# A change to a kernel

A Trainium2 kernel in raw Bass. Each change is traced through the code before it is run; then its result is given, and at the end why.

## The inputs

From the reference program:

~~~python
kernel_name = 'mk_macaron_d1_jaxref_r8_7745a9'
~~~

The reference program's inputs, by name, type and shape:

~~~text
L0_attn_x: float32 [8, 1024, 128]
L0_attn_Wq: float32 [128, 128]
L0_attn_bq: float32 [128]
L0_attn_Wk: float32 [128, 128]
L0_attn_bk: float32 [128]
L0_attn_Wv: float32 [128, 128]
L0_attn_bv: float32 [128]
L0_attn_Wo: float32 [128, 128]
L0_attn_bo: float32 [128]
L0_ffn_wqkv: float32 [2, 128, 1536]
L0_ffn_q_scale: float32 [2, 64]
L0_ffn_k_scale: float32 [2, 64]
L0_ffn_wo: float32 [2, 512, 128]
L0_ffn_ln_g: float32 [2, 128]
L0_ffn_ln_b: float32 [2, 128]
L0_ffn_w1: float32 [2, 128, 682]
L0_ffn_b1: float32 [2, 682]
L0_ffn_w2: float32 [2, 341, 128]
L0_ffn_b2: float32 [2, 128]
~~~

## The kernel

This version passes the check below. Parts that the changes do not touch are left out, as marked.

~~~python
from contextlib import ExitStack
import numpy as np
import concourse.bass as bass
from concourse import mybir
F32 = mybir.dt.float32
BF16 = mybir.dt.bfloat16
ACT = mybir.ActivationFunctionType
ALU = mybir.AluOpType
AX_X = mybir.AxisListType.X
P = 128
HEADS, DH, WIN = 8, 64, 64
INNER = HEADS * DH
HALF = P // 2
DEPTH = 2
LAYERS = 2 * DEPTH
HID = int(P * 4 * 2 / 3)
HID_CHUNKS = [(c, min(P, HID - c)) for c in range(0, HID, P)]
GROUP = 4
# ... lines 19 to 25 stand in the diff
def rotary_tables(n):
    half = np.arange(0, DH, 2, dtype=np.float32)
    inv_freq = (1.0 / (10000.0 ** (half / DH).astype(np.float64))).astype(np.float32)
    t = np.arange(n, dtype=np.float32)
    freqs = (t[:, None] * inv_freq[None, :]).astype(np.float64)
    base = ((half + 0.4 * DH) / (1.4 * DH)).astype(np.float32)
# ... lines 32 to 38 stand in the diff
    return out.astype(np.float32)
def window_masks():
    i = np.arange(P)[:, None] % WIN
# ... lines 42 to 47 left out
        self.L, self.row, self.n, self.m = L, row, n, m
class Group:
    def __init__(self, L, row, n, pairs, i):
        self.L, self.row, self.n, self.pairs, self.i = L, row, n, pairs, i
# ... lines 52 to 54 left out
def wait(engine, semaphore, value):
    if value > 0:
        engine.wait_ge(semaphore, value)
def before(t, k, times=1):
    return times * (t.n + 1 - k)
def macaron(nc, x_in, wq_in, bq_in, wk_in, bk_in, wv_in, bv_in, wo_att_in, bo_in,
            wqkv_in, qs_in, ks_in, wo_in, lng_in, lnb_in, w1_in, b1_in, w2_in, b2_in,
            rot_in, mask_in, id_in, out):
    B, N, D = x_in.shape
    MT = N // P
    NT = B * MT
    NG = NT // GROUP
# ... lines 67 to 71 left out
    with ExitStack() as ctx:
        sb = lambda n, s, dt=F32: ctx.enter_context(nc.sbuf_tensor(n, s, dt))
        sem = lambda n: ctx.enter_context(nc.semaphore(n))
        X = sb("X", [P, NT, D])
        Y = sb("Y", [P, NT, D])
        ident = sb("ident", [P, P])
        neg_half = sb("neg_half", [P, 16])
        ones_row = sb("ones_row", [1, P])
        psum = ctx.enter_context(nc.psum_tensor("psum", [P, 8 * BANK], F32))
        def bank(i, lo=0, hi=BANK, rows=slice(0, P)):
            return psum[rows, i * BANK + lo:i * BANK + hi]
        wqkv = sb("wqkv", [P, 3 * INNER])
        wo = sb("wo", [P, INNER // P, P])
# ... lines 85 to 94 left out
        sin = sb("sin", [P, MT, 2, DH])
        mask = sb("mask", [P, 2, BANK], BF16)
        ident16 = sb("ident16", [P, P], BF16)
        windows16 = sb("windows16", [P, P], BF16)
# ... lines 99 to 114 stand in the diff
            sb(n, [P, MT]) for n in ("half_even", "half_diff", "half_diff_sq", "spread", "spread_eps"))
        mean, var_eps, rstd = (sb(n, [P, 2, MT]) for n in ("mean", "var_eps", "rstd"))
        hid2 = sb("hid2", [P, 2, GCOLS])
# ... lines 118 to 120 left out
        shared = sb("shared", [P, 10 * N])
        h = shared[:, 0:3 * N].rearrange("p (i m d) -> p i m d", i=3, m=MT)
# ... lines 123 to 135 stand in the diff
        xT = qk_cos[:]
# ... lines 137 to 155 left out
        (ident_in, consts_in, consts_done, wa_in, w1_in_sem, w2_in_sem, scales_in, b1_psum, tables_ready,
# ... lines 157 to 170 stand in the diff
         vo_ready, shift_ready, ones_done, g_scores, th_half_ready, th_full_ready, mix_ready, theta_ready,
         top_ready, bias_ready, g_probs_ready, pT_psum, pT_ready, out_psum, g_rsum_ready, g_o, x_ready) = map(
            sem, """w_in wt_psum wt_ready fold_psum fold_ready xT_psum xT_ready proj_psum proj_ready vo_psum
            vo_ready shift_ready ones_done g_scores th_half_ready th_full_ready mix_ready theta_ready
# ... lines 175 to 178 left out
        heads = lambda t: t.rearrange("p (h d) -> p h d", d=DH)
        def tile_at(L, row):
            return Tile(L, row, L * NT + row, row % MT) if 0 <= row < NT else None
        def group_at(L, row):
            return Group(L, row, L * NG + row, L * NP + row // 2, row % 2) if 0 <= row < NG else None
# ... lines 184 to 187 left out
        def fills(L, g):
            return over(L) and g - NG >= -4
# ... lines 190 to 212 left out
        def pair(L, g, c):
            k = 3 * (g - two_pairs_from(L)) + c
# ... lines 215 to 228 stand in the diff
                return None
# ... lines 230 to 234 left out
        def _(sp):
# ... lines 236 to 277 left out
            def load_global():
                sp.wait_ge(pv_ready, NT * DEPTH)
                for i, t in enumerate((wq_in, wk_in, wv_in, wo_att_in)):
                    sp.dma_start(w_att[:, i, :], t).then_inc(w_in, 16)
                for i, t in enumerate((bq_in, bk_in, bv_in)):
                    sp.dma_start(bias[:, i:i + 1], t.rearrange("(p o) -> p o", o=1)).then_inc(w_in, 16)
                sp.dma_start(bo, bo_in.rearrange("(o p) -> o p", o=1)).then_inc(w_in, 16)
            def store(b):
# ... lines 286 to 292 stand in the diff
                    sp.dma_start(vprev[0:WIN, t.m % 4], lo).then_inc(vprev_ready[t.m % 4], 16)
# ... lines 294 to 315 left out
            sp.dma_start(rot[:], rot_in.rearrange("t (m p) d -> p t m d", p=P)).then_inc(consts_in, 16)
# ... lines 317 to 319 left out
            sp.dma_start(mask32, mask_in.rearrange("t p c -> p t c")).then_inc(consts_in, 16)
# ... lines 321 to 327 stand in the diff
        @block.gpsimd
# ... lines 329 to 340 stand in the diff
                wait(pool, z_ready, 2 * GROUP * (pairs - 1))
                nc.gpsimd.tensor_tensor(rstd[:, pairs % 2, :], var_eps[:, pairs % 2, :], neg_half[:, 0:MT],
                                        ALU.pow).then_inc(rstd_ready, 1)
            def normalise(T, rows):
# ... lines 345 to 350 left out
                nc.gpsimd.tensor_tensor(ln_rstd[:, q:q + n], ln_rstd[:, q:q + n], neg_half[:, 0:n],
                                        ALU.pow).then_inc(ln_root, 1)
                pool.wait_ge(ln_root, len(units))
                for i, row in enumerate(rows):
                    nc.gpsimd.tensor_scalar(Y[:, row, :], X[:, row, :], ln_moments[:, q + i, 0:1],
# ... lines 356 to 364 stand in the diff
                    deviation(L, 0)
                if s == NT - 1:
                    deviation(L, 1)
            def halves(L, g):
# ... lines 369 to 388 left out
        @block.scalar
# ... lines 390 to 406 stand in the diff
                x = x_bank(t)
                nc.scalar.copy(hT[0:HALF, t.m * P:(t.m + 1) * P], bank(x, 0, P, slice(0, HALF))).then_inc(hT_ready, 1)
# ... lines 409 to 415 stand in the diff
                wait(act, v_psum, before(t, 0))
# ... lines 417 to 423 stand in the diff
                    act.wait_ge(probsT_psum, 2 * t.n + i + 1)
                    wait(act, pv_ready, before(t, 1))
                    nc.scalar.copy(probsT[:, cols], bank(6 + i)).then_inc(probsT_ready, 1)
            def rotated(t):
                wait(act, scores_ready, before(t, 2))
                if t.row == 0 and t.L == DEPTH:
                    act.wait_ge(out_psum, NT)
                act.wait_ge(qkT_psum, 2 * t.n + 1)
                src = bank(0).rearrange("p (c n) -> p c n", n=P)
                nc.scalar.copy(kT[:, (t.m + 1) % 4, :, 0:WIN], src[:, :, WIN:P]).then_inc(kT_ready, 1)
                nc.scalar.copy(kT[:, t.m % 4, :, WIN:KT], src).then_inc(kT_ready, 1)
                act.wait_ge(qkT_psum, 2 * t.n + 2)
                nc.scalar.copy(qT[:, t.m % 2].rearrange("p c n -> p (c n)"), bank(qT_bank(t))).then_inc(qT_ready, 1)
            def normal(t):
                act.wait_ge(zT_psum, t.n + 1)
                wait(act, ag_psum, 3 * t.n)
                nc.scalar.copy(zT, bank(7 if t.row else 0)).then_inc(zT_ready, 1)
            def gated(t, c):
                size = HID_CHUNKS[c][1]
                act.wait_ge(ag_psum, 3 * t.n + c + 1)
                wait(act, hid_ready, 3 * t.n + c - 2)
                if c == 0:
                    act.wait_ge(b1_ready, 2 * t.L + 2)
# ... lines 447 to 478 stand in the diff
                gated(t, 0)
                if new:
                    tokens(new)
# ... lines 482 to 485 left out
                if new:
                    squares(new, 1)
# ... lines 488 to 494 stand in the diff
                for kind, i in first_pieces(L, g):
# ... lines 496 to 511 left out
            def global_slot(k):
                if t := query_at(k - 1):
# ... lines 514 to 519 left out
                    nc.scalar.activation(g_probs[:, q, :], theta[:, q, :], ACT.Exp, bias=bias_top[:, q:q + 1],
                                         scale=0.1).then_inc(g_probs_ready, 1)
                if t := query_at(k + 1):
# ... lines 523 to 530 left out
                    nc.scalar.activation(th_half[:, t.m % 2, :], s, ACT.Tanh, bias=shift[:, t.par, t.m, 1:2],
                                         scale=0.5).then_inc(th_half_ready, 1)
# ... lines 533 to 547 left out
        def _(dve):
# ... lines 549 to 565 left out
            def gate_biases(L):
# ... lines 567 to 570 left out
                last = HID_CHUNKS[-1][1]
# ... lines 572 to 586 left out
            def maxima(t):
                for i in range(2):
                    s = bank(3 + i).rearrange("p (h k) -> p h k", k=P)
                    wait(dve, scores_ready, before(t, 0))
                    wait(dve, probs_ready, before(t, 1, 2))
# ... lines 592 to 617 stand in the diff
                wait(dve, sum_ready, before(t, 2))
                wait(dve, qkr_ready, before(t, 2))
# ... lines 620 to 625 left out
            def keys(t):
                dve.wait_ge(sq_ready, 2 * t.n + 2)
                cos_part(t, 1)
                wait(dve, floor_ready, before(t, 1))
                nc.vector.tensor_reduce(ssq[:], sq[:].rearrange("p (h d) -> p h d", d=DH), AX_X,
# ... lines 631 to 638 stand in the diff
            def statistics(L, p):
                pairs = L * NP + p
                hp, q = h[:, pairs % 3], pairs % 2
                dve.wait_ge(h_in[pairs % 3], 48 * (pairs // 3 + 1))
                for m in range(MT):
                    nc.vector.bn_stats(stats[:, m, :], hp[:, m, :]).then_inc(stats_ready, 1)
                dve.wait_ge(stats_ready, MT * (pairs + 1))
# ... lines 646 to 666 left out
            def product(t, c):
                size = HID_CHUNKS[c][1]
                dve.wait_ge(gate_ready, 3 * t.n + c + 1)
                wait(dve, mlp_ready, t.n - 1)
                nc.vector.scalar_tensor_tensor(
                    out=hid[c][0:size, t.i, :], in0=bank(pair(t.L, t.row, c)[0][0], rows=slice(0, size)),
                    scalar=b1g[0:size, 0, c:c + 1], in1=gate[c][0:size, :],
                    op0=ALU.add, op1=ALU.mult).then_inc(hid_ready, 1)
# ... lines 675 to 691 left out
            def residual(t):
                dve.wait_ge(mlp_ready, t.n + 1)
                y = Y[:, t.row * GROUP:(t.row + 1) * GROUP, :].rearrange("p m d -> p (m d)")
                nc.vector.tensor_tensor(y, bank(6), y, ALU.add).then_inc(y_ready, 1)
                if t.L % DEPTH == DEPTH - 1:
                    half_done(t)
            def local_slot(L, s):
# ... lines 699 to 720 stand in the diff
                    keys(t)
# ... lines 722 to 734 left out
                if s == NT - 2:
                    centre(group_at(L, 1))
                if s == NT - 1:
# ... lines 738 to 745 stand in the diff
                if u := group_at(L, g + 1):
                    centre(u)
                if u := group_at(L, g - 2):
# ... lines 749 to 842 left out
            nc.vector.memset(neg_half[:], -0.5).then_inc(consts_done, 1)
            nc.vector.memset(ones_row[:], 1.0).then_inc(consts_done, 1)
# ... lines 845 to 851 stand in the diff
            dve.wait_ge(ident_in, 16)
            nc.vector.tensor_copy(ident16[:], ident[:]).then_inc(consts_done, 1)
# ... lines 854 to 860 left out
            residual(group_at(LAYERS - 1, NG - 2))
            residual(group_at(LAYERS - 1, NG - 1))
        @block.tensor
# ... lines 864 to 872 stand in the diff
                        last = nc.tensor.matmul(bank(7, col, col + 1, slice(0, size)),
# ... lines 874 to 907 stand in the diff
                    last = nc.tensor.transpose(bank(7 if t.row else 0, k * P, (k + 1) * P), z[:, t.i, k, :], ident[:])
                last.then_inc(zT_psum, 1)
            def combine(t):
                if t.row == 0:
                    pe.wait_ge(w2_in_sem, 16 * 4 * (t.L + 1))
                pe.wait_ge(hid_ready, 3 * t.n + 3)
                if t.row:
                    pe.wait_ge(y_ready, t.n)
                for k in range(GROUP):
                    for c, (lo, size) in enumerate(HID_CHUNKS):
                        rows = size if c < NC - 1 else size + 1
                        last = nc.tensor.matmul(bank(6, k * P, (k + 1) * P),
                                                hid[c][0:rows, t.i, k * P:(k + 1) * P], w2[0:rows, c, :],
                                                start=(c == 0), stop=(c == NC - 1))
                last.then_inc(mlp_ready, 1)
# ... lines 923 to 929 stand in the diff
                    pe.wait_ge(pT_ready, 2 * NT)
                elif t.row == 0:
                    wait(pe, hid_ready, 3 * NG * t.L)
# ... lines 933 to 941 left out
                for hh in range(4):
                    for i in range(2):
# ... lines 944 to 948 left out
                        last = nc.tensor.matmul(bank(3 + i, hh * P, (hh + 1) * P, slice(WIN, P)), q[:, WIN:P],
                                                k[:, WIN:KT], start=False, stop=True, skip_group_check=True)
                last.then_inc(scores_ready, 1)
            def tokens_transpose(t):
                if t.L % DEPTH == 0:
# ... lines 954 to 963 stand in the diff
                    wait(pe, rot_ready, before(t, 1, 6))
                elif t.L == DEPTH:
                    pe.wait_ge(theta_ready, NT - 1)
# ... lines 967 to 997 stand in the diff
                    pe.wait_ge(wa_in, 32 * (t.L + 1))
                wait(pe, hT_ready, before(t, 0, 2))
                if i == 1:
# ... lines 1001 to 1008 stand in the diff
                    wait(pe, rot_ready, before(t, 1, 6))
                nc.tensor.matmul(bank(i), hT[:, t.m * P:(t.m + 1) * P], wqkv[:, i * INNER:(i + 1) * INNER],
# ... lines 1011 to 1052 stand in the diff
                if u := tile_at(t.L, t.row + 2):
                    pe.wait_ge(rot_ready, 6 * u.n + 3)
# ... lines 1055 to 1061 stand in the diff
                last.then_inc(qkT_psum, 1)
# ... lines 1063 to 1072 stand in the diff
                last.then_inc(qkT_psum, 1)
            def local_slot(L, s):
                tile = lambda d: tile_at(L, s + d)
                if s < 0:
                    if t := tile(4):
# ... lines 1078 to 1135 stand in the diff
                t = group_at(L, g)
                new = tile_at(L + 1, g - NG + 4) if fills(L, g) else None
# ... lines 1138 to 1144 left out
                if new:
                    project_qk(new, 0)
                gates(t, 2)
                if new:
# ... lines 1149 to 1155 stand in the diff
                combine(group_at(L, g - 1))
                if fills(L, g) and (u := tile_at(L + 1, g - NG + 2)):
                    keys_transpose(u)
                    queries_transpose(u)
            def prepare(n, kind, i):
                par, b = n % 2, piece_bank(n)
                if kind == "w" and i == 0:
                    pe.wait_ge(w_in, 16 * 8)
                    pe.wait_ge(hid_ready, 3 * (NG * (DEPTH - 1) + two_pairs_from(DEPTH - 1)))
                    for j in range(3):
                        last = nc.tensor.transpose(bank(0, j * P, (j + 1) * P), w_att[:, j, :], ident[:])
# ... lines 1167 to 1176 left out
                elif kind == "x":
# ... lines 1178 to 1184 left out
                    for m in range(4 * i, 4 * i + 4):
                        last = nc.tensor.transpose(bank(b, (m % 4) * P, (m % 4 + 1) * P), Y[:, MT * n + m, :], ident[:])
# ... lines 1187 to 1271 left out
~~~

## The check

Each version is built for the chip and then run in the instruction-level simulator with its race detector on. The run must end, and the outputs must be finite and agree with the reference within bounds. A version can fail by a data race, a semaphore race, a deadlock, NaN or inf, wrong values, a read of memory that it has not written, or a refusal by the build. The simulator fills memory that was never written with NaN and refuses most reads of bytes that still belong to an earlier tile.

## Change 1, to the kernel above

~~~diff
--- before.py
+++ after.py
@@ -19,7 +19,7 @@
 GCOLS = GROUP * P
 QK_SCALE = 8.0
 MASKED = -1e30
-HD1 = DH + 1
+NORM_SCALE = 256.0
 BANK = 512
 KT = WIN + P
 VU = P + 3
@@ -32,7 +32,7 @@
     power = (t - n // 2) / float(WIN // 2)
     scale = base[None, :].astype(np.float64) ** power[:, None].astype(np.float64)
     cos, sin = np.cos(freqs), np.sin(freqs)
-    q, k = QK_SCALE * scale, 1.0 / scale
+    q, k = NORM_SCALE * QK_SCALE * scale, NORM_SCALE / scale
     pair = lambda a, b: np.concatenate([a, b], axis=-1)
     out = np.stack([pair(cos * q, cos * q), pair(cos * k, cos * k),
                     pair(-sin * q, sin * q), pair(-sin * k, sin * k)])
@@ -99,16 +99,21 @@
         hT = sb("hT", [P, MT * P + 1])
         sq = sb("sq", [P, 2 * INNER])
         ssq = sb("ssq", [P, 16])
-        ssq_floor = sb("ssq_floor", [P, 16])
-        rnorm = sb("rnorm", [P, 16])
+        ssq_floor = sb("ssq_floor", [P, 2, 16])
+        least = sb("least", [P, 16])
+        log_ssq = sb("log_ssq", [P, 16])
+        rough = sb("rough", [P, 2, 16])
+        step = sb("step", [P, 3, 16])
+        rnorm = sb("rnorm", [P, 2, 16])
         qk_cos = sb("qk_cos", [P, 2, 2 * INNER])
         qk_sin = sb("qk_sin", [P, 2, 2 * INNER])
         qkr = sb("qkr", [P, 2 * INNER])
         qT = sb("qT", [P, 2, 4, P])
         kT = sb("kT", [P, 4, 4, KT])
-        v = sb("v", [P, 4, HEADS, HD1])
-        vprev = sb("vprev", [P, 4, HEADS, HD1])
+        v = sb("v", [P, 4, HEADS, DH])
+        vprev = sb("vprev", [P, 4, HEADS, DH])
         neg_max = sb("neg_max", [P, HEADS])
+        total_probs = sb("total_probs", [P, HEADS])
         rsum = sb("rsum", [P, HEADS])
         stats = sb("stats", [P, MT, 6])
         half_even, half_diff, half_diff_sq, spread, spread_eps = (
@@ -123,13 +128,12 @@
         z = shared[:, 3 * N:4 * N].rearrange("p (i k d) -> p i k d", i=2, k=GROUP)
         zT = shared[:, 4 * N:4 * N + GCOLS]
         gate2 = shared[:, 4 * N + GCOLS:5 * N]
-        o = shared[:, 5 * N:5 * N + INNER]
         oT = shared[:, 5 * N + INNER:6 * N]
         probsT = shared[:, 6 * N:7 * N]
-        probs = shared[:, 7 * N:8 * N]
+        probs = [shared[:, 7 * N:8 * N], shared[:, 9 * N:10 * N]]
         hid01 = shared[:, 8 * N:10 * N].rearrange("p (i c n) -> p i c n", i=2, c=2)
-        mask32 = probs.rearrange("p (t c) -> p t c", t=2)
-        gate = [probs[:, 0:GCOLS], probs[:, GCOLS:2 * GCOLS], gate2]
+        mask32 = probs[0].rearrange("p (t c) -> p t c", t=2)
+        gate = [probs[0][:, 0:GCOLS], probs[0][:, GCOLS:2 * GCOLS], gate2]
         hid = [hid01[:, :, 0, :], hid01[:, :, 1, :], hid2[:]]
         two = lambda lo: shared[:, lo * N:(lo + 2) * N].rearrange("p (i n) -> p i n", i=2)
         th_half, th_full, theta, g_probs, g_probsT = (two(2 * i) for i in range(5))
@@ -157,14 +161,14 @@
          w1g_ready, b1_ready, staged_T, hT_ready, qk_psum, v_psum, sq_ready, v_ready, ssq_ready, floor_ready,
          rnorm_ready, rot_ready, sum_ready, qkr_ready, qkT_psum, qT_ready, kT_ready,
          scores_ready, max_ready, probs_ready, probsT_psum, probsT_ready,
-         pv_ready, rsum_ready, o_ready, oT_psum, oT_ready, attn_ready, x1_ready,
+         pv_ready, total_ready, rsum_ready, share_ready, log_ready, rough_ready, step_ready, oT_ready, attn_ready, x1_ready,
          stats_ready, var_ready, eps_ready, rstd_ready, z_ready, zT_psum, zT_ready, ag_psum,
          gate_ready, hid_ready, mlp_ready, y_ready, half_ready, zero_row,
          ln_stat, ln_var, ln_eps, ln_root, ln_ready, stored) = map(sem, """ident_in consts_in consts_done wa_in
          w1_in_sem w2_in_sem scales_in b1_psum tables_ready w1g_ready b1_ready staged_T hT_ready qk_psum v_psum
          sq_ready v_ready ssq_ready floor_ready rnorm_ready rot_ready sum_ready qkr_ready
          qkT_psum qT_ready kT_ready scores_ready max_ready probs_ready probsT_psum probsT_ready
-         pv_ready rsum_ready o_ready oT_psum oT_ready attn_ready x1_ready stats_ready
+         pv_ready total_ready rsum_ready share_ready log_ready rough_ready step_ready oT_ready attn_ready x1_ready stats_ready
          var_ready eps_ready rstd_ready z_ready zT_psum zT_ready ag_psum gate_ready hid_ready
          mlp_ready y_ready half_ready zero_row ln_stat ln_var ln_eps ln_root ln_ready stored""".split())
         (w_in, wt_psum, wt_ready, fold_psum, fold_ready, xT_psum, xT_ready, proj_psum, proj_ready, vo_psum,
@@ -215,14 +219,16 @@
             if k >= 0:
                 return ((2, 3), (4, 5))[k % 2], 3 if k < 2 else 2
             if g == 0:
-                return ((0, 1), (4, 6), (0, 1))[c], None
+                return ((0, 1), (4, 3), (0, 1))[c], None
             return ((2, 3), (4, 5), (0, 1))[c], 3
         def x_bank(t):
             return 1 if t.L and t.row < 5 else 6
         def v_bank(t):
-            return 0 if t.L and t.row < 3 else 5
+            return 0 if t.L and t.row < 2 else 7
         def qT_bank(t):
             return 1 if t.L and t.row < 2 else 2
+        def refined(t):
+            return t.L * (NT - 4) + t.row - 4
         def norm_units(L, s):
             lo = 2 * (s + 4) + 6
             if L % DEPTH:
@@ -286,7 +292,7 @@
                 sp.wait_ge(half_ready, NG + 2 * (b + 1))
                 sp.dma_start(out_rows[b], X[:, b * MT:(b + 1) * MT, :]).then_inc(stored, 16)
             def local_slot(L, s):
-                if t := tile_at(L, s + 3):
+                if t := tile_at(L, s + 2):
                     wait(sp, v_ready, before(t, 0))
                     sp.dma_start(vprev[WIN:P, t.m % 4], v[0:WIN, t.m % 4]).then_inc(vprev_ready[t.m % 4], 16)
                     lo = v[WIN:P, (t.m - 1) % 4] if t.m else v[0:WIN, 0]
@@ -321,7 +327,6 @@
             load_gates(0)
             for b in range(2, B):
                 load_rows(b)
-            sp.wait_ge(consts_done, 3)
             program(local_slot, mlp_slot, global_slot)
             store(B - 1)
             sp.wait_ge(stored, 16 * B)
@@ -329,12 +334,32 @@
         def _(pool):
             def root(t):
                 wait(pool, floor_ready, before(t, 0))
-                wait(pool, qkr_ready, before(t, 1))
-                nc.gpsimd.tensor_tensor(rnorm[:], ssq_floor[:], neg_half[:], ALU.pow).then_inc(rnorm_ready, 1)
+                wait(pool, qkr_ready, before(t, 2))
+                nc.gpsimd.tensor_tensor(rnorm[:, t.m % 2, :], ssq_floor[:, t.m % 2, :], neg_half[:],
+                                        ALU.pow).then_inc(rnorm_ready, 1)
+            def refine(t):
+                i, r = refined(t), rough[:, t.m % 2, :]
+                pool.wait_ge(rough_ready, i + 1)
+                nc.gpsimd.tensor_tensor(step[:, 0, :], r, r, ALU.mult).then_inc(step_ready, 1)
+                pool.wait_ge(step_ready, 3 * i + 1)
+                nc.gpsimd.tensor_tensor(step[:, 1, :], step[:, 0, :], ssq_floor[:, t.m % 2, :],
+                                        ALU.mult).then_inc(step_ready, 1)
+                pool.wait_ge(step_ready, 3 * i + 2)
+                nc.gpsimd.tensor_scalar(step[:, 2, :], step[:, 1, :], -0.5, 1.5, ALU.mult,
+                                        ALU.add).then_inc(step_ready, 1)
+                pool.wait_ge(step_ready, 3 * i + 3)
+                wait(pool, qkr_ready, before(t, 2))
+                nc.gpsimd.tensor_tensor(rnorm[:, t.m % 2, :], r, step[:, 2, :], ALU.mult).then_inc(rnorm_ready, 1)
             def total(t):
                 wait(pool, rot_ready, before(t, 0, 6))
                 both = qk_cos[:, t.m % 2, :]
                 nc.gpsimd.tensor_tensor(both, both, qk_sin[:, t.m % 2, :], ALU.add).then_inc(sum_ready, 1)
+            def shares(t):
+                wait(pool, rsum_ready, before(t, 0))
+                for i in range(2):
+                    part = probs[t.m % 2][:, i * BANK:(i + 1) * BANK].rearrange("p (h k) -> p h k", k=P)
+                    nc.gpsimd.tensor_tensor(part, part, rsum[:, 4 * i:4 * i + 4].unsqueeze(2).to_broadcast([P, 4, P]),
+                                            ALU.mult).then_inc(share_ready, 1)
             def deviation(L, p):
                 pairs = L * NP + p
                 wait(pool, eps_ready, pairs + 1)
@@ -356,9 +381,14 @@
                                             ln_rstd[:, q + i:q + i + 1], ALU.subtract, ALU.mult).then_inc(ln_ready, 1)
             units = []
             def local_slot(L, s):
-                if t := tile_at(L, s + 4):
+                if s < 0 and (t := tile_at(L, s + 4)):
                     root(t)
                     total(t)
+                if s >= 1 and (t := tile_at(L, s + 3)):
+                    total(t)
+                    refine(t)
+                if t := tile_at(L, s):
+                    shares(t)
                 if rows := norm_units(L, s):
                     normalise(2 * NT * (L // DEPTH) + rows[0], rows)
                 if s == NT - 3:
@@ -390,17 +420,26 @@
         def _(act):
             def exponents(t, i):
                 act.wait_ge(max_ready, 2 * t.n + i + 1)
-                wait(act, probsT_psum, before(t, 1, 2))
+                wait(act, probsT_psum, before(t, 2, 2))
                 if t.row == 0 and t.L == DEPTH:
                     act.wait_ge(out_psum, NT)
                 for c in range(4 * i, 4 * i + 4):
-                    last = nc.scalar.activation(probs[:, c * P:(c + 1) * P], bank(3 + i, (c % 4) * P, (c % 4 + 1) * P),
+                    last = nc.scalar.activation(probs[t.m % 2][:, c * P:(c + 1) * P],
+                                                bank(3 + i, (c % 4) * P, (c % 4 + 1) * P),
                                                 ACT.Exp, bias=neg_max[:, c:c + 1])
                 last.then_inc(probs_ready, 1)
             def squares(t, i):
                 act.wait_ge(qk_psum, 2 * t.n + i + 1)
                 wait(act, ssq_ready, before(t, 1))
-                nc.scalar.activation(sq[:, i * INNER:(i + 1) * INNER], bank(i), ACT.Square).then_inc(sq_ready, 1)
+                nc.scalar.activation(sq[:, i * INNER:(i + 1) * INNER], bank(i), ACT.Square,
+                                     scale=NORM_SCALE).then_inc(sq_ready, 1)
+            def rough_root(t):
+                i = refined(t)
+                wait(act, floor_ready, before(t, 0))
+                nc.scalar.activation(log_ssq[:], ssq_floor[:, t.m % 2, :], ACT.Ln).then_inc(log_ready, 1)
+                act.wait_ge(log_ready, i + 1)
+                wait(act, rnorm_ready, before(t, 2))
+                nc.scalar.activation(rough[:, t.m % 2, :], log_ssq[:], ACT.Exp, scale=-0.5).then_inc(rough_ready, 1)
             def tokens(t):
                 wait(act, staged_T, before(t, 0))
                 wait(act, v_psum, before(t, MT - 1))
@@ -409,7 +448,7 @@
                 nc.scalar.copy(hT[HALF:P, t.m * P + 1:(t.m + 1) * P + 1],
                                bank(x, 0, P, slice(HALF, P))).then_inc(hT_ready, 1)
             def outputs(t):
-                wait(act, oT_psum, before(t, 0))
+                wait(act, pv_ready, before(t, 0))
                 wait(act, attn_ready, before(t, 1))
                 nc.scalar.copy(oT, bank(5)).then_inc(oT_ready, 1)
             def values(t):
@@ -417,7 +456,7 @@
                 wait(act, pv_ready, before(t, 4))
                 if u := tile_at(t.L, t.row - 3):
                     act.wait_ge(vprev_ready[u.m % 4], 32 * (u.n // 4 + 1))
-                nc.scalar.copy(v[:, t.m % 4, :, 0:DH], heads(bank(v_bank(t)))).then_inc(v_ready, 1)
+                nc.scalar.copy(v[:, t.m % 4], heads(bank(v_bank(t)))).then_inc(v_ready, 1)
             def weights(t):
                 for i in range(2):
                     cols = slice(i * BANK, (i + 1) * BANK)
@@ -447,32 +486,39 @@
                 nc.scalar.activation(gate[c][0:size, :], bank(pair(t.L, t.row, c)[0][1], rows=slice(0, size)),
                                      ACT.Gelu, bias=b1g[0:size, 1, c:c + 1]).then_inc(gate_ready, 1)
             def local_slot(L, s):
+                if s == 0:
+                    nc.scalar.preload_act_table_set("natural_log_exp_and_others")
+                if s <= 0 and (t := tile_at(L, s + 4)):
+                    tokens(t)
+                if s >= 0 and (t := tile_at(L, s + 2)):
+                    values(t)
                 if t := tile_at(L, s + 4):
-                    tokens(t)
-                if t := tile_at(L, s - 2):
-                    outputs(t)
+                    squares(t, 0)
+                if t := tile_at(L, s):
+                    exponents(t, 0)
+                    exponents(t, 1)
                 if s == NT:
                     gated(group_at(L, 0), 0)
                     gated(group_at(L, 0), 1)
+                if t := tile_at(L, s - 1):
+                    weights(t)
+                if s >= 0 and (t := tile_at(L, s + 5)):
+                    tokens(t)
+                if t := tile_at(L, s + 4):
+                    squares(t, 1)
+                if s < 0 and (t := tile_at(L, s + 2)):
+                    values(t)
+                if t := tile_at(L, s + 2):
+                    rotated(t)
+                if t := tile_at(L, s - 1):
+                    outputs(t)
+                if s >= 1 and (t := tile_at(L, s + 3)):
+                    rough_root(t)
+                if s == NT - 2:
+                    normal(group_at(L, 0))
                 if s == NT + 1:
                     gated(group_at(L, 0), 2)
                     normal(group_at(L, 1))
-                if t := tile_at(L, s):
-                    exponents(t, 0)
-                if t := tile_at(L, s + 4):
-                    squares(t, 0)
-                if t := tile_at(L, s):
-                    exponents(t, 1)
-                if t := tile_at(L, s + 3):
-                    values(t)
-                if t := tile_at(L, s + 4):
-                    squares(t, 1)
-                if t := tile_at(L, s):
-                    weights(t)
-                if t := tile_at(L, s + 2):
-                    rotated(t)
-                if s == NT - 2:
-                    normal(group_at(L, 0))
             def mlp_slot(L, g):
                 t = group_at(L, g)
                 new = tile_at(L + 1, g - NG + 4) if fills(L, g) else None
@@ -488,7 +534,7 @@
                 if u := group_at(L, g + 1):
                     normal(u)
                 if fills(L, g):
-                    if u := tile_at(L + 1, g - NG + 3):
+                    if u := tile_at(L + 1, g - NG + 2):
                         values(u)
                     if u := tile_at(L + 1, g - NG + 2):
                         rotated(u)
@@ -592,26 +638,20 @@
                     nc.vector.tensor_reduce(neg_max[:, 4 * i:4 * i + 4], s, AX_X, ALU.max,
                                             negate=True).then_inc(max_ready, 1)
             def sums(t):
-                wait(dve, pv_ready, before(t, 0))
-                wait(dve, o_ready, before(t, 1, 2))
-                for i, bk in enumerate((7, 2)):
-                    pv = bank(bk, 0, 4 * HD1).rearrange("p (h d) -> p h d", d=HD1)
-                    nc.vector.reciprocal(rsum[:, 4 * i:4 * i + 4], pv[:, :, DH]).then_inc(rsum_ready, 1)
-            def shares(t):
-                dve.wait_ge(rsum_ready, 2 * t.n + 2)
-                wait(dve, oT_psum, before(t, 1))
-                for i, bk in enumerate((7, 2)):
-                    pv = bank(bk, 0, 4 * HD1).rearrange("p (h d) -> p h d", d=HD1)
-                    nc.vector.tensor_tensor(
-                        heads(o)[:, 4 * i:4 * i + 4, :], pv[:, :, 0:DH],
-                        rsum[:, 4 * i:4 * i + 4].unsqueeze(2).to_broadcast([P, 4, DH]),
-                        ALU.mult).then_inc(o_ready, 1)
+                for i in range(2):
+                    part = probs[t.m % 2][:, i * BANK:(i + 1) * BANK].rearrange("p (h k) -> p h k", k=P)
+                    dve.wait_ge(probs_ready, 2 * t.n + i + 1)
+                    nc.vector.tensor_reduce(total_probs[:, 4 * i:4 * i + 4], part, AX_X, ALU.add).then_inc(total_ready, 1)
+            def inverse_sums(t):
+                dve.wait_ge(total_ready, 2 * t.n + 2)
+                wait(dve, share_ready, before(t, 1, 2))
+                nc.vector.reciprocal(rsum[:], total_probs[:]).then_inc(rsum_ready, 1)
             def norms(t):
                 wait(dve, rnorm_ready, before(t, 0))
                 wait(dve, sum_ready, before(t, 0))
                 wait(dve, qkT_psum, before(t, 1, 2))
                 nc.vector.tensor_tensor(heads(qkr[:]), heads(qk_cos[:, t.m % 2, :]),
-                                        rnorm[:].unsqueeze(2).to_broadcast([P, 16, DH]),
+                                        rnorm[:, t.m % 2, :].unsqueeze(2).to_broadcast([P, 16, DH]),
                                         ALU.mult).then_inc(qkr_ready, 1)
             def queries(t):
                 dve.wait_ge(sq_ready, 2 * t.n + 1)
@@ -631,8 +671,8 @@
                                         ALU.add).then_inc(ssq_ready, 1)
                 sin_part(t, 1)
                 wait(dve, ssq_ready, before(t, 0))
-                wait(dve, rnorm_ready, before(t, 1))
-                nc.vector.tensor_scalar_max(ssq_floor[:], ssq[:], 1e-24).then_inc(floor_ready, 1)
+                wait(dve, rnorm_ready, before(t, 2))
+                nc.vector.tensor_tensor(ssq_floor[:, t.m % 2, :], ssq[:], least[:], ALU.max).then_inc(floor_ready, 1)
             def add_heads(t):
                 wait(dve, attn_ready, before(t, 0))
                 nc.vector.tensor_tensor(Y[:, t.row, :], bank(3, 0, P), Y[:, t.row, :], ALU.add).then_inc(x1_ready, 1)
@@ -699,22 +739,20 @@
                 if s == 0 and L % DEPTH:
                     residual(group_at(L - 1, NG - 2))
                     residual(group_at(L - 1, NG - 1))
-                if s == NT + 1:
-                    product(group_at(L, 0), 1)
                 if t := tile_at(L, s):
                     maxima(t)
-                if t := tile_at(L, s - 1):
-                    sums(t)
                 if s == NT - 2:
                     centre(group_at(L, 0))
                 if t := tile_at(L, s + 2):
                     norms(t)
-                if t := tile_at(L, s - 1):
-                    shares(t)
                 if t := tile_at(L, s + 4):
                     queries(t)
-                if t := tile_at(L, s - 2):
+                if t := tile_at(L, s):
+                    sums(t)
+                if s <= NT and (t := tile_at(L, s - 2)):
                     add_heads(t)
+                if t := tile_at(L, s):
+                    inverse_sums(t)
                 if s == 0:
                     gate_biases(L)
                 if t := tile_at(L, s + 4):
@@ -738,8 +776,10 @@
                     statistics(L, 1)
                 if s == NT:
                     product(group_at(L, 0), 0)
+                    product(group_at(L, 0), 1)
                 if s == NT + 1:
                     product(group_at(L, 0), 2)
+                    add_heads(tile_at(L, s - 2))
             def mlp_slot(L, g):
                 t = group_at(L, g)
                 new = tile_at(L + 1, g - NG + 4) if fills(L, g) else None
@@ -845,7 +885,7 @@
             dve.wait_ge(loaded[0], 16)
             for lo in (0, 2, 4):
                 moments(lo, range(lo, lo + 2))
-            nc.vector.memset(v[:, :, :, DH:HD1], 1.0).then_inc(consts_done, 1)
+            nc.vector.memset(least[:], NORM_SCALE ** 2 * 1e-24).then_inc(consts_done, 1)
             nc.vector.memset(hT[HALF:P, 0:1], 0.0).then_inc(consts_done, 1)
             nc.vector.memset(h[0:1, :, 0, HALF:P], 0.0).then_inc(consts_done, 1)
             nc.vector.memset(hid2[:], 1.0).then_inc(consts_done, 1)
@@ -864,9 +904,7 @@
         def _(pe):
             def gate_offsets(L):
                 pe.wait_ge(w1_in_sem, 16 * 9 * (L + 1))
-                wait(pe, zT_ready, NG * L)
-                if L == DEPTH:
-                    pe.wait_ge(vo_ready, 3 * B)
+                pe.wait_ge(v_ready, L * NT + 3)
                 for half in range(2):
                     for c, (lo, size) in enumerate(HID_CHUNKS):
                         col = half * 3 + c
@@ -874,34 +912,39 @@
                                                 w1[:, half * HID + lo:half * HID + lo + size], lnb[:, 0:1],
                                                 start=True, stop=True)
                 last.then_inc(b1_psum, 1)
-            def gates(t, c):
+            def gates(t, c, halves=(0, 1)):
                 banks, lag = pair(t.L, t.row, c)
                 lo, size = HID_CHUNKS[c]
                 if c == 0:
                     pe.wait_ge(zT_ready, t.n + 1)
-                if t.row == 0 and c == 0:
+                if 0 not in halves:
+                    pass
+                elif t.row == 0 and c == 0:
                     pe.wait_ge(w1g_ready, t.L + 1)
                     pe.wait_ge(rot_ready, 6 * NT * (t.L + 1))
                 elif t.row == 0 and c == 1:
                     pe.wait_ge(probs_ready, 2 * NT * (t.L + 1))
-                    pe.wait_ge(probsT_ready, 2 * NT * (t.L + 1) - 1)
                 elif t.row == 0:
                     pe.wait_ge(hid_ready, 3 * t.n + 1)
+                elif t.row == 1 and c == 0:
+                    pe.wait_ge(hid_ready, 3 * (t.n - 1) + 2)
+                    pe.wait_ge(x1_ready, NT * (t.L + 1))
                 else:
                     pe.wait_ge(hid_ready, 3 * t.n + c + 1 - lag)
-                if t.row == 1 and c == 0:
-                    pe.wait_ge(x1_ready, NT * (t.L + 1))
-                for half in range(2):
+                if t.row == 1 and c == 1:
+                    pe.wait_ge(oT_ready, NT * (t.L + 1))
+                for half in halves:
                     last = nc.tensor.matmul(bank(banks[half], rows=slice(0, size)),
                                             w1g[:, half * HID + lo:half * HID + lo + size], zT,
                                             start=True, stop=True)
-                last.then_inc(ag_psum, 1)
+                if 1 in halves:
+                    last.then_inc(ag_psum, 1)
             def normal_transpose(t):
                 pe.wait_ge(z_ready, GROUP * (t.n + 1))
                 if t.row == 0:
                     pe.wait_ge(kT_ready, 2 * NT * (t.L + 1))
                 elif t.row == 1:
-                    pe.wait_ge(o_ready, 2 * NT * (t.L + 1))
+                    pe.wait_ge(probsT_ready, 2 * NT * (t.L + 1))
                 else:
                     pe.wait_ge(zT_ready, t.n)
                 for k in range(GROUP):
@@ -923,7 +966,6 @@
             def scores(t):
                 wait(pe, qT_ready, before(t, 0))
                 wait(pe, kT_ready, before(t, 0, 2))
-                wait(pe, x1_ready, before(t, 3))
                 wait(pe, probs_ready, before(t, 1, 2))
                 if t.row == 0 and t.L == DEPTH:
                     pe.wait_ge(theta_ready, NT)
@@ -954,10 +996,14 @@
                     pe.wait_ge(ln_ready, 2 * NT * (t.L // DEPTH) + t.row + 1)
                 else:
                     pe.wait_ge(y_ready, (t.L - 1) * NG + t.row // GROUP + 1)
-                if x_bank(t) == 6 and t.row < 5:
+                if x_bank(t) == 6 and t.row < 6:
                     wait(pe, hT_ready, before(t, 1, 2))
+                    if t.L == DEPTH and t.row == 5:
+                        pe.wait_ge(g_o, NT)
+                    elif t.row == 5:
+                        wait(pe, y_ready, NG * t.L)
                 elif x_bank(t) == 6:
-                    wait(pe, probsT_ready, 2 * (t.n - 5) + 1)
+                    wait(pe, probsT_ready, 2 * (t.n - 6) + 1)
                 elif u := tile_at(t.L, t.row - 3):
                     wait(pe, qT_ready, before(u, 0))
                 elif t.row:
@@ -967,31 +1013,18 @@
                 else:
                     wait(pe, hid_ready, 3 * (t.L * NG - 4))
                 nc.tensor.transpose(bank(x_bank(t), 0, P), Y[:, t.row, :], ident[:]).then_inc(staged_T, 1)
-            def heads_transpose(t):
-                wait(pe, o_ready, before(t, 0, 2))
-                if u := tile_at(t.L, t.row + 4):
-                    wait(pe, v_ready, before(u, 0))
-                else:
-                    wait(pe, oT_ready, before(t, 1))
-                for c in range(INNER // P):
-                    last = nc.tensor.transpose(bank(5, c * P, (c + 1) * P), o[:, c * P:(c + 1) * P], ident[:])
-                last.then_inc(oT_psum, 1)
             def weigh_values(t):
                 pe.wait_ge(vprev_ready[t.m % 4], 32 * (t.n // 4 + 1))
-                if u := tile_at(t.L, t.row + 2):
-                    wait(pe, qT_ready, before(u, 0))
-                wait(pe, o_ready, before(t, 1, 2))
+                wait(pe, oT_ready, before(t, 1))
                 pe.wait_ge(probsT_ready, 2 * t.n + 2)
-                for h in range(HEADS):
-                    at_h = (h % 2) * BANK + (h // 2) * P
-                    col = (h % 4) * HD1
-                    bk = (7, 2)[h // 4]
-                    nc.tensor.matmul(bank(bk, col, col + HD1, slice(WIN, P)),
-                                     probsT[:, at_h + WIN:at_h + P], v[:, t.m % 4, h, :],
-                                     start=True, stop=True)
-                    last = nc.tensor.matmul(bank(bk, col, col + HD1, slice(0, WIN)),
-                                            probsT[:, at_h:at_h + WIN], vprev[:, t.m % 4, h, :],
-                                            start=True, stop=True)
+                for hh in range(HEADS // 2):
+                    for w, keys in enumerate((vprev, v)):
+                        for i in range(2):
+                            at = i * BANK + hh * P + w * WIN
+                            last = nc.tensor.matmul(bank(5, hh * P + w * WIN, hh * P + (w + 1) * WIN,
+                                                         slice(DH * i, DH * i + DH)),
+                                                    keys[:, t.m % 4, 2 * hh + i, :], probsT[:, at:at + WIN],
+                                                    start=True, stop=True)
                 last.then_inc(pv_ready, 1)
             def project_qk(t, i):
                 if t.row == 0 and i == 0:
@@ -1001,8 +1034,6 @@
                     wait(pe, rot_ready, before(t, 1, 6))
                 elif u := tile_at(t.L, t.row - 3):
                     wait(pe, kT_ready, before(u, 0, 2))
-                elif t.row == 2 and t.L:
-                    wait(pe, v_ready, t.n - 1)
                 elif t.row == 0 and t.L == DEPTH:
                     pe.wait_ge(theta_ready, NT - 1)
                 else:
@@ -1011,42 +1042,39 @@
                                  start=True, stop=True).then_inc(qk_psum, 1)
             def project_v(t):
                 if v_bank(t) == 0:
-                    wait(pe, rot_ready, 6 * (t.n + 1) + 3)
-                elif u := tile_at(t.L, t.row - 5):
-                    wait(pe, oT_ready, before(u, 0))
+                    wait(pe, rot_ready, 6 * (t.n + 2) + 3)
+                elif u := tile_at(t.L, t.row - 4):
+                    wait(pe, probsT_ready, before(u, 0, 2))
+                elif t.row == 3:
+                    pe.wait_ge(b1_ready, 2 * t.L + 2)
+                elif t.L:
+                    wait(pe, zT_ready, NG * t.L)
+                    if t.L == DEPTH:
+                        pe.wait_ge(vo_ready, 3 * B)
                 else:
                     wait(pe, v_ready, before(t, 1))
                 nc.tensor.matmul(bank(v_bank(t)), hT[:, t.m * P:(t.m + 1) * P], wqkv[:, 2 * INNER:3 * INNER],
                                  start=True, stop=True).then_inc(v_psum, 1)
             def project_out(t):
                 wait(pe, oT_ready, before(t, 0))
-                if u := tile_at(t.L, t.row + 2):
-                    pe.wait_ge(probs_ready, 2 * u.n + 1)
+                if u := tile_at(t.L, t.row + 3):
+                    wait(pe, qT_ready, before(u, 0))
                 else:
                     wait(pe, x1_ready, before(t, 1))
                 for c in range(INNER // P):
-                    last = nc.tensor.matmul(bank(3, 0, P), oT[:, c * P:(c + 1) * P], wo[:, c, :],
+                    last = nc.tensor.matmul(bank(2, 0, P), oT[:, c * P:(c + 1) * P], wo[:, c, :],
                                             start=(c == 0), stop=(c == INNER // P - 1))
                 last.then_inc(attn_ready, 1)
             def weights_transpose(t, i):
-                pe.wait_ge(probs_ready, 2 * t.n + i + 1)
+                pe.wait_ge(share_ready, 2 * t.n + i + 1)
                 wait(pe, probsT_ready, before(t, 1, 2))
-                if t.row == 0:
-                    if i == 0 and t.L == DEPTH:
-                        pe.wait_ge(g_o, NT)
-                    elif i == 0 and t.L:
-                        wait(pe, y_ready, NG * t.L)
-                    elif i == 0:
-                        pe.wait_ge(hT_ready, before(tile_at(t.L, 4), 0, 2))
-                    else:
-                        pe.wait_ge(b1_ready, 2 * t.L + 2)
-                elif i == 1:
-                    wait(pe, o_ready, before(t, 1, 2))
-                elif u := tile_at(t.L, t.row + 4):
+                if i == 1 and (u := tile_at(t.L, t.row + 3)):
+                    wait(pe, v_ready, before(u, 0))
+                elif i == 0 and (u := tile_at(t.L, t.row + 5)):
                     wait(pe, hT_ready, before(u, 0, 2))
                 for c in range(4 * i, 4 * i + 4):
                     last = nc.tensor.transpose(bank(6 + i, (c % 4) * P, (c % 4 + 1) * P),
-                                               probs[:, c * P:(c + 1) * P], ident[:])
+                                               probs[t.m % 2][:, c * P:(c + 1) * P], ident[:])
                 last.then_inc(probsT_psum, 1)
             def keys_transpose(t):
                 wait(pe, qkr_ready, before(t, 0))
@@ -1055,7 +1083,7 @@
                 else:
                     wait(pe, kT_ready, before(t, 1, 2))
                 if t.row < 2 and t.L:
-                    pe.wait_ge(v_ready, t.n + 2)
+                    pe.wait_ge(v_ready, t.n + 1)
                 for c in range(4):
                     last = nc.tensor.transpose(bank(0, c * P, (c + 1) * P),
                                                qkr[:, INNER + c * P:INNER + (c + 1) * P], ident[:])
@@ -1063,10 +1091,10 @@
             def queries_transpose(t):
                 if t.row < 2 and t.L:
                     pe.wait_ge(rot_ready, 6 * (t.n + 3))
-                elif t.row < 3:
+                elif t.row < 4:
                     wait(pe, qT_ready, before(t, 1))
-                elif u := tile_at(t.L, t.row - 3):
-                    wait(pe, o_ready, before(u, 0, 2))
+                elif u := tile_at(t.L, t.row - 4):
+                    wait(pe, x1_ready, before(u, 0))
                 for c in range(4):
                     last = nc.tensor.transpose(bank(qT_bank(t), c * P, (c + 1) * P),
                                                qkr[:, c * P:(c + 1) * P], ident[:])
@@ -1078,58 +1106,50 @@
                         tokens_transpose(t)
                         project_qk(t, 0)
                         project_qk(t, 1)
-                    if t := tile(3):
+                    if t := tile(2):
                         project_v(t)
+                        keys_transpose(t)
+                        queries_transpose(t)
+                elif s < NT:
+                    if s == 0:
+                        tokens_transpose(tile(4))
+                        if L % DEPTH:
+                            combine(group_at(L - 1, NG - 1))
+                        if L == 0:
+                            pe.wait_ge(consts_done, 10)
+                    if t := tile(2):
+                        project_v(t)
+                    scores(tile(0))
+                    if t := tile(4):
+                        project_qk(t, 0)
+                        project_qk(t, 1)
+                    if t := tile(-2):
+                        project_out(t)
+                    if s == 0:
+                        gate_offsets(L)
+                    if t := tile(-1):
+                        weights_transpose(t, 0)
+                        weights_transpose(t, 1)
+                    if t := tile(5):
+                        tokens_transpose(t)
                     if t := tile(2):
                         keys_transpose(t)
                         queries_transpose(t)
-                elif s == 0:
-                    tokens_transpose(tile(4))
-                    if L % DEPTH:
-                        combine(group_at(L - 1, NG - 1))
-                    project_qk(tile(4), 0)
-                    if L == 0:
-                        pe.wait_ge(consts_done, 10)
-                    scores(tile(0))
-                    project_v(tile(3))
-                    project_qk(tile(4), 1)
-                    gate_offsets(L)
-                    weights_transpose(tile(0), 0)
-                    weights_transpose(tile(0), 1)
-                    keys_transpose(tile(2))
-                    queries_transpose(tile(2))
-                elif s < NT:
-                    scores(tile(0))
-                    if t := tile(4):
-                        tokens_transpose(t)
-                    if t := tile(-2):
-                        heads_transpose(t)
-                    weigh_values(tile(-1))
-                    if t := tile(4):
-                        project_qk(t, 0)
-                    if t := tile(3):
-                        project_v(t)
-                    if t := tile(4):
-                        project_qk(t, 1)
-                    if t := tile(-2):
-                        project_out(t)
-                    weights_transpose(tile(0), 0)
-                    weights_transpose(tile(0), 1)
-                    if t := tile(2):
-                        keys_transpose(t)
-                        queries_transpose(t)
+                    if t := tile(-1):
+                        weigh_values(t)
                     if s == NT - 2:
                         normal_transpose(group_at(L, 0))
                     if s == NT - 1:
                         gates(group_at(L, 0), 0)
                 elif s == NT:
-                    heads_transpose(tile(-2))
+                    project_out(tile(-2))
                     gates(group_at(L, 0), 1)
+                    weights_transpose(tile(-1), 0)
+                    weights_transpose(tile(-1), 1)
+                    gates(group_at(L, 0), 2, halves=(0,))
                     weigh_values(tile(-1))
-                    project_out(tile(-2))
+                    gates(group_at(L, 0), 2, halves=(1,))
                 else:
-                    heads_transpose(tile(-2))
-                    gates(group_at(L, 0), 2)
                     normal_transpose(group_at(L, 1))
                     project_out(tile(-2))
             def mlp_slot(L, g):
@@ -1149,7 +1169,7 @@
                     project_qk(new, 1)
                 if u := group_at(L, g + 1):
                     normal_transpose(u)
-                if fills(L, g) and (u := tile_at(L + 1, g - NG + 3)):
+                if fills(L, g) and (u := tile_at(L + 1, g - NG + 2)):
                     project_v(u)
                 if len(pieces) > 1:
                     prepare(0, *pieces[1])
~~~

### Trace

**1. Hunks in order.**
- Constants and tables: `HD1` goes, `NORM_SCALE = 256.0` comes; q and k rotary tables gain the factor.
- Buffers: `ssq_floor`, `rnorm` get two slots; `least`, `log_ssq`, `rough`, `step`, `total_probs` are new; `v`, `vprev` lose the ones column; `o` goes; `probs` becomes two areas, the second at columns 9N to 10N.
- Semaphores: `o_ready`, `oT_psum` go; `total_ready`, `share_ready`, `log_ready`, `rough_ready`, `step_ready` come.
- Banks: `pair` for group 0, c = 1 becomes (4, 3); `v_bank` becomes 7 or 0; `refined` is new.
- SP: `vprev` load moves to `s + 2`; one `consts_done` wait goes.
- Pool: `root`, new `refine`, new `shares`, slot order.
- ACT: `exponents` to two slots, scaled `squares`, `rough_root`, `outputs` on `pv_ready`, new slot order and a table preload.
- DVE: `sums`, `inverse_sums`, `norms`, floor by `least`, slot order; `add_heads` appears as unchanged context.
- PE: `gates` halves, `normal_transpose`, `scores` loses its `x1_ready` wait, `tokens_transpose`, `heads_transpose` removed, `weigh_values` into bank 5, `project_v`, `project_out` into bank 2, transposes, slot order.

**2. Norm scaling.** Does the 256 cancel? `squares` uses `scale=NORM_SCALE`, so ssq grows by 65536 and its inverse root shrinks by 256. The tables carry `NORM_SCALE`, and `least` is `NORM_SCALE ** 2 * 1e-24`. It cancels.

**3. Which rows get which root.** At s = -4 to -1, `root` covers rows 0 to 3. At s = 0 neither branch acts; at s = 1, `tile_at(L, s + 3)` is row 4, and `refined` gives 0 for L = 0. The last is s = NT - 4, row NT - 1, index NT - 5. For L = 1, row 4 gives NT - 4, so the count is continuous. `rough_root` uses the same guard, so `rough_ready >= i + 1` has its producer. The Pool chain waits on `step_ready` 3i+1, 3i+2, 3i+3, matching its three increments. `r * (1.5 - 0.5 r² ssq)` is one Newton step. `norms` needs row 4 at s = 2, one slot later. Closed.

**4. Softmax sums.** `sums` waits `probs_ready` 2n+1 and 2n+2 and increments `total_ready` twice; `inverse_sums` waits 2n+2. `rsum` is rewritten only after `share_ready` of the previous tile, twice. `shares` scales `probs` in place after `rsum_ready`, and `weights_transpose` waits `share_ready` 2n+i+1. `exponents` reuses the slot after `probsT_psum` of two tiles back. Closed by those lines.

**5. Values in bank 5.** The stationary operand is `keys[:, slot, 2*hh+i, :]`, 128 by 64, and the moving one is 64 columns of `probsT`; the output takes 64 partitions at 0 or 64. Columns hh·128 + w·64 end at 512. Each matmul is a complete group, so a `start` that clears bits loses no sum. `outputs` waits `pv_ready`; the next tile waits `oT_ready` of the previous. Closed.

**6. The output projection.** The writer is now `nc.tensor.matmul(bank(2, 0, P), oT...)` with `last.then_inc(attn_ready, 1)`. The reader, a context line in the DVE hunk, is `nc.vector.tensor_tensor(Y[:, t.row, :], bank(3, 0, P), Y[:, t.row, :], ALU.add).then_inc(x1_ready, 1)`. Does anything put the projection in bank 3? `project_out` is the printed producer of `attn_ready`, and it names bank 2. Bank 3 holds scores: `scores` writes `bank(3 + i, ...)`. At s = 2 the DVE does `maxima(2)`, `sums(2)`, then `add_heads(0)`, which adds tile 2's head 0 scores to Y row 0. The values are wrong on every schedule.

**7. Does this also race?** The removed line in `scores` is `wait(pe, x1_ready, before(t, 3))`, which formerly protected this read. A middle trip: at s = 2 the PE runs `project_out(0)`, later `queries_transpose(4)`, whose row 4 takes `wait(pe, x1_ready, before(u, 0))` with u = row 0. So `scores(3)` in slot 3 comes after `add_heads(0)`. Ordered by accident there.

**8. The last trips.** That protection needs `tile(2)`, so it ends after s = NT - 3. At s = NT - 2 there is no `queries_transpose`. The DVE runs `add_heads(NT - 4)` after `sums(NT - 2)`, reading bank 3. On the PE:
- `weights_transpose(NT - 3)` waits `share_ready`, which stems from DVE slot NT - 3.
- `normal_transpose(group 0)` waits `z_ready` and `kT_ready`; `centre` precedes `sums` and `add_heads` in the DVE slot.
- `gates(group_at(L, 0), 0)` comes only after the next `scores`.

Then `scores(NT - 1)` waits `qT_ready`, `kT_ready` and `probs_ready` of tile NT - 2; the last comes from ACT, and `add_heads` starts after the same increments. Nothing orders PE's write of bank 3 against DVE's read. The `x1_ready` wait in `project_out(NT - 3)` stands after `scores(NT - 1)`.

**9. Slot NT.** `project_out(NT - 2)` waits `x1_ready` for tile NT - 3. Then `gates(group 0, 1)` writes banks (4, 3), guarded by `probs_ready` for the whole layer. `add_heads(NT - 2)` waits only `attn_ready` of that projection and reads bank 3. PE may write it at once, and ACT's `gated(..., 1)` reads bank 3 too. This is a second unordered pair. The Trainium skill's PSUM page says accesses by two engines to one bank and quadrant collide, even at disjoint columns, and reads against reads also count.

**10. Other effects of step 6.** Masked scores near -1e30 could enter Y, and the squares in the statistics could overflow; the lines that add the mask are left out. This makes non-finite intermediates possible. Whether the checker stops on an inf that is not in an output is not shown by any line.

**11. Other waits.** `gate_offsets` waits `v_ready` L·NT + 3, tile 2's values; `project_v(2)` precedes it in slot 0 and `values` runs at s = 0. `project_v(3)` at s = 1 waits `b1_ready`, from `gate_biases` at s = 0. No cycle shows.

**12. Weighing.** The bank mismatch corrupts Y from tile 0 on, a fault seen in the values at the end. The same read leaves PE writes to bank 3 unordered at slots NT - 1 and NT of the first layer, and a race detector should report that while the run is under way. The forecast is a data race on bank 3, with non-finite or wrong values as the alternatives.

Verdict before the run: it fails with a data race (chance of passing: 3 in 100).

### Result

The version produced NaN or inf.

~~~text
NonfiniteError: stats has 1009 nonfinite elements, 98.53515625%
~~~

## Trying a fix

Step 6 found this fault: `project_out` writes bank 2 while `add_heads` still adds bank 3, the scores. The message's 1009 nonfinite elements in `stats`, 98.53515625%, fit step 10: masked scores near -1e30 likely entered Y and overflowed when squared. `add_heads` has to read bank 2.

~~~diff
--- before.py
+++ after.py
@@ -676,5 +676,5 @@
             def add_heads(t):
                 wait(dve, attn_ready, before(t, 0))
-                nc.vector.tensor_tensor(Y[:, t.row, :], bank(3, 0, P), Y[:, t.row, :], ALU.add).then_inc(x1_ready, 1)
+                nc.vector.tensor_tensor(Y[:, t.row, :], bank(2, 0, P), Y[:, t.row, :], ALU.add).then_inc(x1_ready, 1)
             def statistics(L, p):
                 pairs = L * NP + p
~~~

The add now reads what `attn_ready` announces. In bank 2, `queries_transpose` waits `x1_ready` of four rows back, `project_out` waits `qT_ready` of three rows ahead or the previous `x1_ready`, and group 1's gates wait for the whole layer's `x1_ready`. Bank 3 loses its late reader, so both unordered pairs of the trace vanish. No count changes. The remaining risk is a second fault, hidden by the early stop, in the new slot orders or in left-out lines. Chance of passing: 88 in 100.

The patched version passed the check.

The run confirms that adding from bank 2 suffices for the check; the patched version was not run on a chip. The patch cures the fault and gives up nothing of the change. Moving `project_out` back to `bank(3, 0, P)` would be another place, but it would need the removed waits again. The mask's part in the overflow rests on left-out lines, as "likely" says. The run tests neither that nor the races of steps 8 and 9.

## Why change 1 failed

A reader must name the bank its producer writes: `wait(dve, attn_ready, before(t, 0))` orders the add after the projection's write, and that write is in bank 2. The rule comes from the code. Before the change both sides named bank 3, with `probs_ready` ahead of the projection's write and `x1_ready` ahead of later scores. A chip would add the same wrong bank, so it would be harmed too; that is not run.

The trace in hindsight. Step 6 found the cause, and step 10 named the right symptom, an overflow of the squares in the statistics. It then left open whether an inf outside the outputs stops the run, although the check lists NaN or inf among the failures. Step 12 then went wrong. It called the corruption a fault "seen in the values at the end" and put the race first.

Step 8's race starts at slot NT - 2, in `add_heads(NT - 4)`. In that same slot `centre(group_at(L, 0))` stands ahead of `add_heads` on the DVE. It needs the first pair's statistics, and `deviation(L, 0)` on Pool is placed at `s == NT - 3`. The first statistics thus likely precede both races of steps 8 and 9, and a value fault certain on every schedule should have ranked first.

Neither race was shown by the run. The patched version reads bank 2, so neither bank 3 pair remains there. The removed `x1_ready` wait in `scores` was needed for bank 3 only while the projection lived in it.

To carry over. When a change moves a matmul's output to another PSUM bank, check that every reader behind its semaphore names the new bank. If one does not, follow what the old bank holds, mask constants included, to the first operation that can overflow before ranking a race ahead of it.
